# A change to a kernel

A Trainium2 kernel in Tile for eight cores. Each change is traced through the code before it is run; then its result is given, and at the end why.

## The inputs

From the reference program:

~~~python
kernel_name = 'mk_vit_tower_d1_tok_img1024_r4_1e1252'
~~~

The reference program's inputs, by name, type and shape, before any split over the cores:

~~~text
x: bfloat16 [8, 3, 256, 256]
L0_tok_scharr: bfloat16 [2, 1, 3, 3]
L0_attn_norm1_w: bfloat16 [256]
L0_attn_norm1_b: bfloat16 [256]
L0_attn_norm2_w: bfloat16 [256]
L0_attn_norm2_b: bfloat16 [256]
L0_attn_wq: bfloat16 [256, 256]
L0_attn_wk: bfloat16 [256, 256]
L0_attn_wv: bfloat16 [256, 256]
L0_attn_wo: bfloat16 [256, 256]
L0_attn_w1: bfloat16 [1024, 256]
L0_attn_b1: bfloat16 [1024]
L0_attn_w2: bfloat16 [256, 1024]
L0_attn_b2: bfloat16 [256]
L0_attn_ls1: bfloat16 [256]
L0_attn_ls2: bfloat16 [256]
L0_ffn_gate_w: bfloat16 [16, 256]
L0_ffn_w1: bfloat16 [16, 128, 256]
L0_ffn_w3: bfloat16 [16, 128, 256]
L0_ffn_w2: bfloat16 [16, 256, 128]
L0_ffn_sw1: bfloat16 [128, 256]
L0_ffn_sw3: bfloat16 [128, 256]
L0_ffn_sw2: bfloat16 [256, 128]
~~~

## The kernel

This version passes the check below.

~~~python
import numpy as np
from concourse import bass, mybir
F32 = mybir.dt.float32
F32R = mybir.dt.float32r
BF16 = mybir.dt.bfloat16
ALU = mybir.AluOpType
ACTF = mybir.ActivationFunctionType
AX = mybir.AxisListType
NEG = -1.0e30
EPS = 1e-5
GRAY = (0.2989, 0.587, 0.114)
def input_shard_spec():
    e8 = ("core_a", "core_b", "hbm")
    return {
        "x": (e8, None, None, None),
        "L0_attn_w1": (e8, None),
        "L0_attn_w2": (None, e8),
        "L0_ffn_w1": (e8, None, None),
        "L0_ffn_w3": (e8, None, None),
        "L0_ffn_w2": (e8, None, None),
    }
def _bf16(a):
    import ml_dtypes
    return np.ascontiguousarray(a).astype(ml_dtypes.bfloat16)
def _consts():
    p = np.arange(128)
    dst = p[:, None] - p[None, :]
    c = np.where((dst >= 0) & (dst < 125), 0.0, NEG)
    w = np.where(p[None, :] >= p[:, None] + 4, 0.0, NEG)
    inv = 1.0 / 10000.0 ** (np.arange(0, 16, 2, dtype=np.float32) / 16)
    fr = np.arange(256, dtype=np.float32)[:, None] * inv[None, :]
    emb = np.concatenate([fr, fr], axis=1)
    cos, sin = np.cos(emb), np.sin(emb)
    sgn = np.concatenate([-np.ones(8), np.ones(8)])
    cosT = np.tile(cos.T, (8, 1))
    sinT = np.tile((sin * sgn[None, :]).T, (8, 1))
    late = np.concatenate([w, c, w.T, c.T, cosT, sinT], axis=1)
    f = np.zeros((128, 26), np.float32)
    f[:, 0] = (p // 16) % 2 == 0
    f[:, 1] = (p // 16) % 2 == 1
    f[:, 2] = p % 32 == 16
    f[:, 3] = p % 32 == 0
    f[:, 4] = -0.5
    for dj in range(3):
        for ch in range(3):
            f[dj * 3 + ch, 8 + dj:26:3] = 0.5 * GRAY[ch]
            f[dj * 3 + ch, 6] = dj != 0
            f[dj * 3 + ch, 7] = dj != 2
    sel = np.kron(np.eye(8), np.ones((1, 128)))
    gs = []
    for g in GRAY:
        hi = float(_bf16(np.float32([g]))[0])
        gs += [hi, float(_bf16(np.float32([np.float32(g) - np.float32(hi)]))[0])]
    return _bf16(late), f, _bf16(sel), gs
class _InOrder:
    def __init__(self, tc, eng):
        self._tc, self._eng = tc, eng
    def __getattr__(self, name):
        f = getattr(self._eng, name)
        def call(*a, **k):
            r = f(*a, **k)
            return self._tc.keep_in_program_order(r)
        return call
def kernel(tc, ins, outs):
    nc = tc.nc
    ins = {k: v[tuple(slice(None) for _ in v.shape)] for k, v in ins.items()}
    out = outs[0][:, :, :]
    V, S, G, T = (_InOrder(tc, e) for e in (nc.vector, nc.scalar, nc.gpsimd, nc.tensor))
    GF = nc.gpsimd
    cl, cf, csel, gs = _consts()
    d_cl = nc.inline_tensor(cl, name="const_late")
    d_cf = nc.inline_tensor(cf, name="const_f")
    d_sel = nc.inline_tensor(csel, name="const_sel")
    x = ins["x"]
    grp = [list(range(8))]
    with (
        tc.sbuf_pool(name="sb", bufs=1) as sb,
        tc.sbuf_pool(name="rot", bufs=4) as rot,
        tc.psum_pool(name="ps", bufs=8) as psp,
        tc.tile_pool(name="dr", bufs=1, space=bass.MemoryType.DRAM) as drp,
    ):
        def st(name, shape, dt=BF16):
            return sb.tile(shape, dt, name=name)
        def bank(dt=F32):
            return psp.tile([128, 512 if dt in (F32, F32R) else 1024], dt, name="b", tag="b")
        xs = st("xs", [128, 3, 2, 256])
        xv = x.rearrange("b c (i p) w -> (b c) p i w", p=128)
        sch = ins["L0_tok_scharr"]
        scb = st("scb", [128, 18])
        xh = st("xh", [9, 2, 256])
        cF = st("cF", [128, 26], F32)
        cG = st("cG", [128, 6, 128])
        SP = _InOrder(tc, nc.sync)
        S.dma_start(out=scb[:], in_=bass.AP(sch.tensor, sch.offset, [[0, 128], [1, 18]]))
        S.preload_act_table(ACTF.Exp)
        SP.dma_start(out=xs[:, 0], in_=xv[0])
        SP.dma_start(out=xs[:, 1], in_=xv[1])
        SP.dma_start(out=xs[:, 2], in_=xv[2])
        SP.dma_start(out=cF[:], in_=d_cf[:, :])
        SP.dma_start(out=xh[:].rearrange("p r w -> p (r w)"),
                     in_=bass.AP(x.tensor, x.offset + 127 * 256 - 1, [[1, 3], [65536, 3], [1, 512]]))
        wq = st("wqn", [128, 4, 2, 256])
        def load_w(n):
            SP.dma_start(out=wq[:, n], in_=ins["L0_attn_" + ("wq", "wk", "wv", "wo")[n]].rearrange("(a p) d -> p a d", p=128))
        load_w(0)
        load_w(1)
        vec = st("vec", [8, 128])
        vec2 = st("vec2", [4, 128])
        vrow = {}
        def load_v(names):
            for n in names:
                r = len(vrow)
                vrow[n] = 2 * r
                t = vec[2 * r:2 * r + 2] if r < 4 else vec2[2 * r - 8:2 * r - 6]
                SP.dma_start(out=t, in_=ins["L0_attn_" + n].rearrange("(a p) -> a p", p=128))
        load_v(("norm1_w", "norm1_b", "ls1", "ls2"))
        load_w(2)
        sw = st("sw", [128, 3, 256])
        SP.dma_start(out=sw[:, 0], in_=ins["L0_ffn_sw1"][:, :])
        SP.dma_start(out=sw[:, 1], in_=ins["L0_ffn_sw3"][:, :])
        SP.dma_start(out=sw[:, 2].rearrange("p (a h) -> p a h", a=2),
                     in_=ins["L0_ffn_sw2"].rearrange("(a p) h -> p a h", p=128))
        gw = st("gw", [16, 256])
        SP.dma_start(out=gw[:], in_=ins["L0_ffn_gate_w"][:, :])
        mw = st("mw", [128, 2, 3, 256])
        SP.dma_start(out=mw[:, :, 0], in_=ins["L0_ffn_w1"].rearrange("e h d -> h e d"))
        SP.dma_start(out=mw[:, :, 1], in_=ins["L0_ffn_w3"].rearrange("e h d -> h e d"))
        for e in range(2):
            SP.dma_start(out=mw[:, e, 2].rearrange("p (a h) -> p a h", a=2),
                         in_=ins["L0_ffn_w2"][e].rearrange("(a p) h -> p a h", p=128))
        cL = st("cL", [128, 512 + 512])
        SP.dma_start(out=cL[:], in_=d_cl[:, :])
        fw1 = st("fw1", [128, 256])
        SP.dma_start(out=fw1[:], in_=ins["L0_attn_w1"][:, :])
        fw2 = st("fw2", [128, 2, 128])
        SP.dma_start(out=fw2[:], in_=ins["L0_attn_w2"].rearrange("(a p) f -> p a f", p=128))
        load_w(3)
        load_v(("norm2_w", "norm2_b"))
        zz = st("zz", [128, 256])
        sm4 = st("sm4", [128, 4, 128])
        gr = st("gr", [128, 2, 258], F32R)
        hb = st("hb", [9, 2, 2, 128], F32R)
        Mz = st("Mz", [128, 2, 2, 288])
        va = st("va", [128, 2, 16, 17])
        ones = st("ones", [1, 128])
        V.memset(zz[:], 0.0)
        V.memset(sm4[:], 0.0)
        V.memset(gr[:, :, 0:1].bitcast(F32), 0.0)
        V.memset(gr[:, :, 257:258].bitcast(F32), 0.0)
        V.memset(hb[:].bitcast(F32), 0.0)
        V.memset(va[:, :, :, 16:17], 1.0)
        V.memset(ones[:], 1.0)
        for k, off, val in ((0, 0, 1.0), (1, 1, 0.5), (2, 0, 0.5), (3, -1, 0.5)):
            G.affine_select(sm4[:, k], sm4[:, k], [[1, 128]], ALU.not_equal, val, base=-off, channel_multiplier=-1)
        ident = sm4[:, 0]
        b1r = st("b1r", [128, 128])
        brow = st("brow", [1, 2, 256])
        sel = st("sel", [128, 1024])
        xhm = st("xhm", [9, 2, 256], F32R)
        scf = st("scf", [128, 18], F32)
        for n in range(6):
            V.tensor_scalar(cG[:, n], ident, gs[n], None, ALU.mult)
        V.tensor_copy(scf[:], scb[:])
        bm = st("bm", [128, 6, 128], F32R)
        def spin(n):
            w_ = bank()
            for _ in range(n):
                T.matmul(w_[:, 0:256], zz[:, 0:128], zz[:], start=True, stop=True)
        def spinb(n, w_):
            for _ in range(n):
                T.matmul(w_[:, 0:256], zz[:, 0:128], zz[:], start=True, stop=True)
        spin(12)
        pgr = [bank(), bank()]
        for n in range(6):
            for i in range(2):
                T.matmul(pgr[i][:, 0:256], cG[:, n], xs[:, n // 2, i], start=n == 0, stop=n == 5)
        tmps = [st("bt%d" % q, [128, 128]) for q in range(6)]
        sc = lambda q, di: scf[:, (q // 3) * 9 + di * 3 + q % 3:(q // 3) * 9 + di * 3 + q % 3 + 1]
        for q in range(6):
            S.activation(tmps[q][:], sm4[:, 1], ACTF.Copy, scale=sc(q, 0))
        for i in range(2):
            S.copy(gr[:, i, 1:257], pgr[i][:, 0:256])
        def band(q, di):
            V.scalar_tensor_tensor(bm[:, q] if di == 2 else tmps[q][:], sm4[:, di + 1], sc(q, di), tmps[q][:], ALU.mult, ALU.add)
        hs = st("hs", [9, 18], F32)
        band(0, 1)
        band(1, 1)
        band(0, 2)
        band(2, 1)
        band(1, 2)
        V.tensor_tensor(hs[:], scb[0:9, :], cF[0:9, 8:26], ALU.mult)
        band(2, 2)
        with nc.allow_low_precision(reason="sums with one nonzero term"):
            for side, di, col in ((0, 2, 127), (1, 0, 0)):
                V.tensor_reduce(hb[:, side, :, col], hs[:].rearrange("p (o i j) -> p o i j", o=2, i=3)[:, :, di],
                                AX.X, ALU.add)
        for q in (3, 4):
            band(q, 1)
        for q in (3, 4):
            band(q, 2)
        V.memset(Mz[:], 0.0)
        tg = [st("tg%d" % k, [128, 128]) for k in range(2)]
        for k in range(2):
            G.tensor_scalar(tg[k][:], sm4[:, k + 2], sc(5, k + 1), None, ALU.mult)
        G.tensor_tensor(tg[0][:], tg[0][:], tg[1][:], ALU.add)
        G.tensor_tensor(bm[:, 5], tg[0][:], tmps[5][:], ALU.add)
        G.tensor_copy(xhm[:], xh[:])
        G.tensor_scalar(xhm[:, :, 0:1], xh[:, :, 0:1], cF[0:9, 6:7], None, ALU.mult)
        G.tensor_scalar(xhm[:, :, 255:256], xh[:, :, 255:256], cF[0:9, 7:8], None, ALU.mult)
        G.memset(b1r[:], 0.0)
        G.memset(sel[:], 0.0)
        G.dma_start(out=b1r[0:8], in_=ins["L0_attn_b1"].rearrange("(a p) -> a p", p=128))
        G.dma_start(out=brow[:, 0], in_=ins["L0_attn_b2"].rearrange("(a d) -> a d", a=1))
        G.dma_start(out=brow[:, 1], in_=ins["L0_attn_ls2"].rearrange("(a d) -> a d", a=1))
        G.dma_start(out=sel[0:8], in_=d_sel[:, :])
        eb = [bank() for _ in range(2)]
        ecol = lambda i, o: eb[i][:, o * 256:o * 256 + 256]
        wT = st("wT", [128, 4, 2, 256])
        wR = st("wR", [128, 2, 2, 256])
        def wtrans(n0, ns=2):
            wp = bank(BF16)
            for n in range(ns):
                for k in range(2):
                    for a in range(2):
                        T.transpose(wp[:, n * 512 + k * 256 + a * 128:n * 512 + k * 256 + a * 128 + 128],
                                    wq[:, n0 + n, a, k * 128:k * 128 + 128], ident)
            return wp
        def convmm(q, i):
            T.matmul(ecol(i, q // 3), bm[:, q], gr[:, i, q % 3:q % 3 + 256], start=q == 0, stop=True, skip_group_check=True)
        wqk = wtrans(0)
        S.copy(wT[:, 0:2].rearrange("p n k e -> p (n k e)"), wqk[:])
        identr = st("identr", [128, 128], F32R)
        V.tensor_copy(identr[:], ident)
        for q in range(3):
            for i in range(2):
                convmm(q, i)
        for i in range(2):
            for o in range(2):
                T.matmul(ecol(i, o), hb[:, i, o], xhm[:, 1 - i], start=False, stop=True, skip_group_check=True)
            for q in range(3, 6):
                convmm(q, i)
        wpv = wtrans(2, 1)
        h = st("h", [128, 2, 256], F32)
        ab = st("ab", [128, 2, 2, 256], F32)
        xin = st("xin", [128, 2, 256], F32R)
        xn = st("xn", [128, 2, 256])
        for i, o in ((0, 0), (0, 1), (1, 0), (1, 1)):
            S.activation(ab[:, i, o], ecol(i, o), ACTF.Abs)
        def bn(src, name):
            b = st("bn" + name, [128, 6], F32)
            V.bn_stats(b[:], src)
            return b
        def aggr(b, name):
            mv = st("mv" + name, [128, 2], F32)
            V.bn_aggr(mv[:], b[:])
            return mv
        def rpow(eng, dst, src, n):
            eng.tensor_tensor(dst, src, cF[:, 4:5].to_broadcast([128, n]), ALU.pow)
        def rstd(b, name):
            return rstd2(aggr(b, name), name)
        def rstd2(mv, name):
            ve = st("ve" + name, [128, 1], F32)
            r_ = st("r" + name, [128, 1], F32)
            V.tensor_scalar(ve[:], mv[:, 1:2], EPS, None, ALU.add)
            rpow(GF, r_[:], ve[:], 1)
            return mv, r_
        rr, mvs, ves = [], [], []
        def outer(i):
            mv = aggr(bns[i], "o%d" % i)
            ve = st("veo%d" % i, [128, 2], F32)
            r_ = st("rro%d" % i, [128, 2], F32)
            V.tensor_scalar(ve[:, 1:2], mv[:, 1:2], 1.0 + EPS, EPS * EPS, ALU.mult, ALU.add)
            V.tensor_scalar(ve[:, 0:1], mv[:, 1:2], EPS, None, ALU.add)
            rpow(G, r_[:, 1:2], ve[:, 1:2], 1)
            mvs.append(mv)
            ves.append(ve)
            rr.append(r_)
        V.tensor_tensor(h[:, 0], ab[:, 0, 0], ab[:, 0, 1], ALU.add)
        bns = [bn(h[:, 0], "0")]
        V.tensor_tensor(h[:, 1], ab[:, 1, 0], ab[:, 1, 1], ALU.add)
        outer(0)
        bns.append(bn(h[:, 1], "1"))
        outer(1)
        for i in range(2):
            rpow(G, rr[i][:, 0:1], ves[i][:, 0:1], 1)
        for i in range(2):
            G.tensor_scalar(xin[:, i], h[:, i], mvs[i][:, 0:1], rr[i][:, 0:1], ALU.subtract, ALU.mult)
        vecT = st("vecT", [128, 12], F32)
        def vtrans(src, r0, n):
            vp = bank(BF16)
            T.transpose(vp[:, 0:n], src[:], ident[0:n, 0:n])
            S.copy(vecT[:, r0:r0 + n], vp[:, 0:n])
        vtrans(vec, 0, 8)
        vc = lambda k, j: vecT[:, vrow[k] + j:vrow[k] + j + 1]
        def xnorm(i):
            V.tensor_scalar(xn[:, i], h[:, i], mvs[i][:, 0:1], rr[i][:, 1:2], ALU.subtract, ALU.mult)
        src = wqk[:].rearrange("p (h two e) -> p h two e", two=2, e=8)
        dst = wR[:].rearrange("p n k (h two e) -> p (n k h) two e", two=2, e=8)
        S.copy(dst[:, :, 0], src[:, :, 1])
        S.copy(dst[:, :, 1], src[:, :, 0])
        S.copy(wT[:, 2].rearrange("p k e -> p (k e)"), wpv[:, 0:512])
        swT = st("swT", [128, 768])
        gwT = st("gwT", [128, 2, 16], F32R)
        spin(5)
        sp = bank(BF16)
        for m in range(3):
            for dk in range(2):
                T.transpose(sp[:, m * 256 + dk * 128:m * 256 + dk * 128 + 128],
                            sw[:, m, dk * 128:dk * 128 + 128], ident)
        for dk in range(2):
            T.transpose(sp[:, 768 + dk * 16:768 + dk * 16 + 16], gw[:, dk * 128:dk * 128 + 128], ident[0:16, 0:16])
        S.copy(swT[:], sp[:, 0:768])
        ml = st("ml", [128, 2, 768])
        def mtrans(e):
            mp = bank(BF16)
            for m in range(3):
                for dk in range(2):
                    T.transpose(mp[:, m * 256 + dk * 128:m * 256 + dk * 128 + 128],
                                mw[:, e, m, dk * 128:dk * 128 + 128], ident)
            return mp
        mp0 = mtrans(0)
        S.copy(ml[:, 0], mp0[:, 0:768])
        mp1 = mtrans(1)
        xnorm(0)
        mWC = cL[:, 0:256]
        mC = cL[:, 128:256]
        mWCt = cL[:, 256:512]
        mCt = cL[:, 384:512]
        h1 = st("h1", [128, 2, 256])
        q0 = st("q0", [128, 2, 2, 256])
        kt = st("kt", [128, 2, 2, 256])
        tsl = [slice(0, 128), slice(128, 256)]
        def tr2(src, idm=None, dt=BF16):
            p = bank(dt)
            for dk in range(2):
                T.transpose(p[:, dk * 128:dk * 128 + 128], src[:, dk * 128:dk * 128 + 128], ident if idm is None else idm)
            return p
        def affine_v(p, dst, i, wk, bk):
            for dk in range(2):
                V.tensor_scalar(dst[:, dk, tsl[i]], p[:, dk * 128:dk * 128 + 128], vc(wk, dk), vc(bk, dk), ALU.mult, ALU.add)
        def qkmm(i):
            pb = [bank(), bank()]
            for u, wsrc in enumerate((wT, wR)):
                for n in range(2):
                    for et in range(2):
                        for dk in range(2):
                            c = (n * 2 + et) * 128
                            T.matmul(pb[u][:, c:c + 128], wsrc[:, n, dk, et * 128:et * 128 + 128], h1[:, dk, tsl[i]],
                                     start=dk == 0, stop=dk == 1)
            return pb
        def rope(i, pb):
            b3 = [128, 4, 128]
            ta = rot.tile(b3, BF16, name="ropa", tag="ropa")
            tb = rot.tile(b3, BF16, name="ropb", tag="ropb")
            qk = rot.tile(b3, BF16, name="qk", tag="qk")
            v4 = lambda t: t[:].rearrange("p (a t) -> p a t", a=4)
            V.tensor_tensor(ta[:], v4(pb[0]), cL[:, 512:768][:, tsl[i]].unsqueeze(1).to_broadcast(b3), ALU.mult)
            V.tensor_tensor(tb[:], v4(pb[1]), cL[:, 768:1024][:, tsl[i]].unsqueeze(1).to_broadcast(b3), ALU.mult)
            V.tensor_tensor(qk[:], ta[:], tb[:], ALU.add)
            for par in range(2):
                V.tensor_scalar(q0[:, :, par, tsl[i]], qk[:, 0:2], cF[:, par:par + 1], None, ALU.mult)
            for par in range(2):
                S.activation(kt[:, :, par, tsl[i]], qk[:, 2:4], ACTF.Identity, bias=cF[:, 2 + par:3 + par],
                             scale=cF[:, par:par + 1])
        def vmm(i, pv):
            for dk in range(2):
                T.matmul(pv[:, i * 256:i * 256 + 256], h1[:, dk, tsl[i]], wT[:, 2, dk], start=i == 0 and dk == 0, stop=True,
                         skip_group_check=True)
        def vcopy(i, pv):
            S.copy(va[:, i, :, 0:16], pv[:, i * 256:i * 256 + 256].rearrange("p (h e) -> p h e", e=16))
        p0 = tr2(xn[:, 0])
        affine_v(p0, h1, 0, "norm1_w", "norm1_b")
        xnorm(1)
        p1_ = tr2(xn[:, 1])
        pb0 = qkmm(0)
        for dk in range(2):
            S.activation(h1[:, dk, tsl[1]], p1_[:, dk * 128:dk * 128 + 128], ACTF.Identity, bias=vc("norm1_b", dk),
                         scale=vc("norm1_w", dk))
        S.copy(gwT[:].rearrange("p k e -> p (k e)"), sp[:, 768:800])
        S.copy(ml[:, 1], mp1[:, 0:768])
        for a in range(2):
            V.tensor_scalar(fw2[:, a], fw2[:, a], vc("ls2", a), None, ALU.mult)
        fl = st("fl", [128, 512])
        fp = bank(BF16)
        for dk in range(2):
            T.transpose(fp[:, dk * 128:dk * 128 + 128], fw1[:, dk * 128:dk * 128 + 128], ident)
            T.transpose(fp[:, 256 + dk * 128:256 + dk * 128 + 128], fw2[:, dk], ident)
        pb1 = qkmm(1)
        S.copy(fl[:], fp[:, 0:512])
        for a in range(2):
            V.tensor_scalar(wq[:, 3, a], wq[:, 3, a], vc("ls1", a), None, ALU.mult)
        rope(0, pb0)
        fall = st("fall", [128, 8, 512])
        mall = st("mall", [128, 8, 1536])
        b2l = st("b2l", [1, 256])
        GF.tensor_tensor(b2l[:], brow[:, 0], brow[:, 1], ALU.mult)
        at = st("at", [128, 2, 256])
        qm = st("qm", [128, 2, 2, 256])
        def mm1(o_, l, r_, first=False):
            T.matmul(o_, l, r_, start=first, stop=True, skip_group_check=True)
        def mview(i):
            return Mz[:, i, :, 16:272].rearrange("p e (a j r) -> p e j a r", a=2, j=4)[:, :, :, :, 0]
        def masks(bk, i, m):
            for j in range(len(bk)):
                w_ = m.shape[1]
                mm1(bk[j][:].rearrange("p (h s) -> p h s", s=w_), ident, m.unsqueeze(1).to_broadcast([128, 512 // w_, w_]))
        def pass1(i, ets, sb_, js=range(4)):
            ts = slice(i * 128, i * 128 + 128)
            nb = i + 1
            n = 0
            for et in ets:
                for par in range(2):
                    for j in js:
                        rows = slice(32 * j, 32 * j + 32)
                        mm1(sb_[j][:, n:n + 128 * nb], q0[rows, et, par, ts], kt[rows, et, par, 0:128 * nb], n == 0)
                    n += 128 * nb
            masks([sb_[j] for j in js], i, mWC if i else mC)
            return sb_
        def rowmax(i, ets, sb_, js):
            for j in js:
                o_ = mview(i)[:, :, j] if i == 0 else mview(i)[:, ets[0], j]
                src = sb_[j][:].rearrange("p (h s) -> p h s", s=128 * (i + 1))
                if i == 0:
                    src = src.rearrange("p (e a) s -> p e a s", e=2)
                V.tensor_reduce(o_, src, AX.X, ALU.max, negate=True)
        def shiftq(i, ets, mb, full=False):
            sl = [(et, par) for et in ets for par in range(2)]
            if full:
                for n, (et, par) in enumerate(sl):
                    mm1(mb[:, n * 128:n * 128 + 128], ident, q0[:, et, par, tsl[i]], n == 0)
            for n, (et, par) in enumerate(sl):
                mm1(mb[:, n * 128:n * 128 + 128], Mz[:, i, et, par * 144:par * 144 + 128], ident, n == 0 and not full)
        def addq(i, ets, mb, full=False):
            e0, e1 = ets[0], ets[-1] + 1
            d, m_ = qm[:, e0:e1, :, tsl[i]], mb[:, 0:256 * len(ets)].rearrange("p (e a t) -> p e a t", a=2, t=128)
            if full:
                S.copy(d, m_)
            else:
                V.tensor_tensor(d, m_, q0[:, e0:e1, :, tsl[i]], ALU.add)
        def scoreT(i, ets, qb, js=range(4)):
            ts = slice(i * 128, i * 128 + 128)
            n = 0
            for et in ets:
                for par in range(2):
                    for blk in range(i + 1):
                        for j in js:
                            rows = slice(32 * j, 32 * j + 32)
                            mm1(qb[j][:, n:n + 128], kt[rows, et, par, blk * 128:blk * 128 + 128], qm[rows, et, par, ts], n == 0)
                        n += 128
        pt = {k: st("pt%d%d" % k, [128, 4, 512]) for k in ((0, 0), (1, 0), (1, 1))}
        def expT(i, ets, qb, j):
            masks([qb[j]], i, mWCt if i else mCt)
            expo(i, ets, qb, j)
        def expo(i, ets, qb, j):
            S.activation(pt[i, ets[0]][:, j], qb[j][:], ACTF.Exp, scale=0.25)
        def pvmm(i, ets, po):
            nb = i + 1
            p_ = pt[i, ets[0]]
            for n, et in enumerate(ets):
                for j in range(4):
                    for par in range(2):
                        hd = n * 8 + j * 2 + par
                        for blk in range(nb):
                            c = ((n * 2 + par) * nb + blk) * 128
                            T.matmul(po[:, hd * 17:hd * 17 + 17], p_[:, j, c:c + 128], va[:, blk, et * 8 + j * 2 + par],
                                     start=blk == 0, stop=blk == nb - 1)
        def anorm(i, ets, po):
            nh = 8 * len(ets)
            pr = po[:, 0:nh * 17].rearrange("p (h e) -> p h e", e=17)
            rc = rot.tile([128, 16, 1], F32, name="rc", tag="rc")
            V.reciprocal(rc[:, 0:nh], pr[:, :, 16:17])
            yield
            e0 = ets[0] * 128
            V.tensor_tensor(at[:, i, e0:e0 + nh * 16].rearrange("p (h e) -> p h e", e=16), pr[:, :, 0:16],
                            rc[:, 0:nh].to_broadcast([128, nh, 16]), ALU.mult)
            yield
        aT = st("aT", [128, 2, 256])
        hx = st("hx", [128, 2, 256], F32R)
        xn2 = st("xn2", [128, 2, 256])
        h2 = st("h2", [128, 2, 256])
        gf = st("gf", [128, 2, 1024])
        hp = st("hp", [128, 2, 256], F32)
        def wo_tr(i, k, p):
            T.transpose(p[:, k * 64:k * 64 + 64].bitcast(BF16), at[:, i, k * 128:k * 128 + 128], ident)
        def wo_cp(i, p):
            (S.copy if i else V.tensor_copy)(aT[:, :, tsl[i]], p[:, 0:128].bitcast(BF16).rearrange("p (k t) -> p k t", k=2))
        def wo_mm(i, pw):
            for k in range(2):
                T.matmul(pw[:, 0:256], aT[:, k, tsl[i]], wT[:, 3, k], start=False, stop=k == 1)
        def wo_in(i, pw):
            T.matmul(pw[:, 0:256], identr[:], xin[:, i], start=True, stop=False)
        def resid(i, pw):
            b_ = bn(pw[:, 0:256], "2%d" % i)
            yield
            mv = aggr(b_, "2%d" % i)
            yield
            yield rstd2(mv, "2%d" % i)
        def hsum(i, pw):
            V.tensor_tensor(hx[:, i], pw[:, 0:256], h[:, i], ALU.add)
        def xnorm2(i, pw, mr):
            V.tensor_scalar(xn2[:, i], pw[:, 0:256], mr[0][:, 0:1], mr[1][:], ALU.subtract, ALU.mult)
        def ffn_bias(pf):
            for half in range(2):
                T.matmul(pf[half][:], b1r[:], sel[:, half * 512:half * 512 + 512], start=True, stop=True, skip_group_check=True)
        def tr2n(i, p):
            for dk in range(2):
                T.transpose(p[:, dk * 64:dk * 64 + 64].bitcast(BF16), xn2[:, i, dk * 128:dk * 128 + 128], ident)
            return p[:, 0:128].bitcast(BF16)
        def ffn_up(i, pf):
            for half in range(2):
                for z in range(4):
                    r = half * 4 + z
                    for dk in range(2):
                        mm1(pf[half][:, z * 128:z * 128 + 128], fall[:, r, dk * 128:dk * 128 + 128], h2[:, dk, tsl[i]])
        def gelu(i, pf):
            for half in range(2):
                S.activation(gf[:, i, half * 512:half * 512 + 512], pf[half][:], ACTF.Gelu)
        def ffn_down(i, half, pf2):
            if half == 0:
                T.matmul(pf2[:, 0:256], identr[:], hx[:, i], start=True, stop=False)
                T.matmul(pf2[:, 0:256], ones[:], b2l[:], start=False, stop=False)
            for r in range(4 * half, 4 * half + 4):
                T.matmul(pf2[:, 0:256], gf[:, i, r * 128:r * 128 + 128], fall[:, r, 256:512], start=False, stop=r == 7)
        xT = st("xT", [128, 2, 256])
        xTr = st("xTr", [128, 2, 256], F32R)
        cbs = st("cbs", [128, 2, 2048])
        PIECES = ((0, 0, 256), (1, 0, 256))
        res = [st("res%d" % k, [128, c1 - c0]) for k, (i, c0, c1) in enumerate(PIECES)]
        def ln3a(i, pf2):
            return rstd(bn(pf2[:, 0:256], "3%d" % i), "3%d" % i)
        def hcopy(i, pf2):
            S.copy(hp[:, i], pf2[:, 0:256])
        def xnorm3(i, pf2, mr):
            mv, r_ = mr
            xf = rot.tile([128, 256], F32R, name="xf", tag="xf")
            V.tensor_scalar(xf[:], pf2[:, 0:256], mv[:, 0:1], r_[:], ALU.subtract, ALU.mult)
            return xf
        def xtr(i, xf, p):
            for dk in range(2):
                T.transpose(p[:, dk * 128:dk * 128 + 128].bitcast(F32R), xf[:, dk * 128:dk * 128 + 128], identr[:])
            V.tensor_copy(xT[:, :, tsl[i]], p[:, 0:256].rearrange("p (k t) -> p k t", k=2))
        def xtr_r(i, p):
            S.copy(xTr[:, :, tsl[i]], p[:, 0:256].rearrange("p (k t) -> p k t", k=2))
        def gmm(i, pg):
            for dk in range(2):
                mm1(pg[:, i * 16:i * 16 + 16], xTr[:, dk, tsl[i]], gwT[:, dk], i == 0 and dk == 0)
        def gate(i, pg):
            f16 = lambda n, dt=F32, w=16: st(n + str(i), [128, w], dt)
            v8, lx, th, dn, ex, sm, cb = f16("v8", w=8), f16("lx"), f16("th"), f16("dn"), f16("ex"), f16("sm", w=1), f16("cb", BF16)
            L = pg[:, i * 16:i * 16 + 16]
            V.max(v8[:], L)
            yield cb
            V.tensor_scalar(lx[:], L, v8[:, 0:1], None, ALU.subtract)
            S.activation(th[:], lx[:], ACTF.Tanh, scale=0.5)
            yield cb
            V.tensor_scalar(dn[:], th[:], -1.0, 1.0, ALU.mult, ALU.add)
            yield cb
            V.reciprocal(dn[:], dn[:])
            yield cb
            V.scalar_tensor_tensor(ex[:], th[:], 1.0, dn[:], ALU.add, ALU.mult)
            yield cb
            V.scalar_tensor_tensor(ex[:], L, v8[:, 3:4], ex[:], ALU.is_ge, ALU.mult, accum_out=sm[:])
            yield cb
            V.reciprocal(sm[:], sm[:])
            yield cb
            V.tensor_scalar(cb[:], ex[:], sm[:], None, ALU.mult)
            yield cb
        def wexp(q):
            return [swT[:]] if q < 0 else [mall[:, 2 * q + z // 2, (z % 2) * 768:(z % 2) * 768 + 768] for z in range(4)]
        def up_begin(i, q, nb):
            if q < 0:
                b_ = nb()
                return [b_[:, 0:128], b_[:, 128:256]]
            return [nb()[:], nb()[:]]
        def up_half(i, q, ph, u):
            for z, w_ in enumerate(wexp(q)):
                for dk in range(2):
                    mm1(ph[u][:, z * 128:z * 128 + 128], w_[:, u * 256 + dk * 128:u * 256 + dk * 128 + 128],
                        xT[:, dk, tsl[i]], z == 0 and dk == 0 and (q >= 0 or u == 0))
        def silu(i, q, ph):
            n = 128 if q < 0 else 512
            si = rot.tile([128, 512], BF16, name="si", tag="si")
            S.activation(si[:, 0:n], ph[0], ACTF.Silu)
            return si
        def act(i, q):
            n = 128 if q < 0 else 512
            return st("ac%d_%d" % (i, q + 1), [128, n])
        def glu(i, q, ph, si):
            ac = act(i, q)
            V.tensor_tensor(ac[:], ph[1], si[:, 0:128 if q < 0 else 512], ALU.mult)
            return ac
        dcb = [drp.tile([16, 128], BF16, name="dcb%d" % i) for i in range(2)]
        scb_ = [st("cbT%d" % i, [16, 128]) for i in range(2)]
        def spread(i, cb, p):
            pv = p[0:16, 256 + i * 64:256 + i * 64 + 64].bitcast(BF16)
            T.transpose(pv, cb[:], ident)
            S.copy(scb_[i][:], pv)
            SP.dma_start(out=dcb[i][:], in_=scb_[i][:])
            for hf in range(2):
                src = dcb[i][8 * hf:8 * hf + 8, :]
                SP.dma_start(out=cbs[:, i, hf * 1024:hf * 1024 + 1024],
                             in_=src.rearrange("e t -> (e t)").unsqueeze(0).to_broadcast([128, 1024]))
        def weigh(i, q, ac):
            V.tensor_tensor(ac[:], ac[:], cbs[:, i, q * 512:q * 512 + 512], ALU.mult)
        def down(i, q, ac, acc, first=False, c0=0, c1=256):
            for z, w_ in enumerate(wexp(q)):
                mm1(acc[:, i * 256 + c0:i * 256 + c1], ac[:, z * 128:z * 128 + 128], w_[:, 512 + c0:512 + c1], first and z == 0)
        def finish(i, acc, res, c0=0, c1=256):
            V.tensor_tensor(res[:], acc[:, i * 256 + c0:i * 256 + c1], hp[:, i, c0:c1], ALU.add)
        both = (0, 1)
        pv = bank()
        vmm(0, pv)
        vmm(1, pv)
        wpo = wtrans(3, 1)
        sb0 = [bank() for _ in range(4)]
        vtrans(vec2, 8, 4)
        vcopy(0, pv)
        vcopy(1, pv)
        S.copy(wT[:, 3].rearrange("p k e -> p (k e)"), wpo[:, 0:512])
        pass1(0, both, sb0)
        rope(1, pb1)
        with tc.collective(replica_groups=grp, shared_outs=[fall[:], mall[:]], sems=2) as cc:
            s0, s1 = cc.sems
            i0 = cc.remote_dma_broadcast_einops(fall[:], fl[:], remote_sem=s0, repeat="R p f -> S p R f")
            i1 = cc.remote_dma_broadcast_einops(mall[:], ml[:].rearrange("p e f -> p (e f)"), remote_sem=s1,
                                                repeat="R p f -> S p R f")
            cc.wait_inc(s0, i0, acquire=[fall[:]])
            cc.wait_inc(s1, i1, acquire=[mall[:]])
        R = [bank() for _ in range(8)]
        B = [R[0], R[3], R[6], R[7], R[4], R[2], R[1], R[5]]
        e0, e1 = (0,), (1,)
        sb10 = [B[0], B[6], B[5], B[1]]
        qb0 = [B[4], B[7], B[2], B[3]]
        rowmax(0, both, sb0, range(4))
        pass1(1, e0, sb10)
        shiftq(0, both, B[4], True)
        addq(0, both, B[4], True)
        rowmax(1, e0, sb10, range(4))
        scoreT(0, both, qb0)
        for j in range(4):
            expT(0, both, qb0, j)
        shiftq(1, e0, B[4])
        sb11 = sb10
        pass1(1, e1, sb11, (0, 1))
        addq(1, e0, B[4])
        rowmax(1, e1, sb11, (0, 1))
        pass1(1, e1, sb11, (2, 3))
        rowmax(1, e1, sb11, (2, 3))
        qb10 = [B[7], B[2], B[3], B[4]]
        scoreT(1, e0, qb10)
        for j in range(4):
            expT(1, e0, qb10, j)
        B = [B[5], B[0], B[1], B[6], B[4], B[2], B[7], B[3]]
        shiftq(1, e1, B[1])
        addq(1, e1, B[1])
        qb11 = [B[3], B[0], B[6], B[5]]
        pvmm(0, both, B[2])
        an0 = anorm(0, both, B[2])
        next(an0)
        next(an0)
        scoreT(1, e1, qb11)
        expT(1, e1, qb11, 0)
        expT(1, e1, qb11, 1)
        expT(1, e1, qb11, 2)
        wo_tr(0, 0, B[7])
        wo_tr(0, 1, B[7])
        wo_cp(0, B[7])
        expT(1, e1, qb11, 3)
        wo_in(0, B[4])
        wo_mm(0, B[4])
        pvmm(1, e0, B[1])
        an1 = anorm(1, e0, B[1])
        rs0 = resid(0, B[4])
        next(rs0)
        next(an1)
        next(rs0)
        next(an1)
        mr0 = next(rs0)
        hsum(0, B[4])
        pf0, pf1 = [B[3], B[0]], [B[6], B[5]]
        ffn_bias(pf0)
        pvmm(1, e1, B[2])
        wo_tr(1, 0, B[7])
        S.preload_act_table(ACTF.Gelu)
        wo_in(1, B[1])
        ffn_bias(pf1)
        an1 = anorm(1, e1, B[2])
        next(an1)
        next(an1)
        xnorm2(0, B[4], mr0)
        wo_tr(1, 1, B[7])
        wo_cp(1, B[7])
        pn0 = tr2n(0, B[4])
        wo_mm(1, B[1])
        affine_v(pn0, h2, 0, "norm2_w", "norm2_b")
        rs1 = resid(1, B[1])
        next(rs1)
        next(rs1)
        mr1 = next(rs1)
        ffn_up(0, pf0)
        gelu(0, pf0)
        hsum(1, B[1])
        ffn_down(0, 0, B[2])
        xnorm2(1, B[1], mr1)
        pn1 = tr2n(1, B[4])
        affine_v(pn1, h2, 1, "norm2_w", "norm2_b")
        ffn_down(0, 1, B[2])
        mg0 = ln3a(0, B[2])
        ffn_up(1, pf1)
        gelu(1, pf1)
        S.preload_act_table(ACTF.Silu)
        xf0 = xnorm3(0, B[2], mg0)
        ffn_down(1, 0, B[7])
        ffn_down(1, 1, B[7])
        xtr(0, xf0, B[1])
        xtr_r(0, B[1])
        acc, misc = B[2], B[4]
        ring = [B[3], B[0], B[5], B[6], B[1], B[7]]
        turn = iter(range(10 ** 6))
        nb = lambda: ring[next(turn) % len(ring)]
        A, U, Z = {}, {}, {}
        def go_up(i, q, mid=None):
            ph = U[i, q] = up_begin(i, q, nb)
            up_half(i, q, ph, 0)
            if mid:
                mid()
            up_half(i, q, ph, 1)
        def go_silu(i, q):
            Z[i, q] = silu(i, q, U[i, q])
        def go_glu(i, q):
            A[i, q] = glu(i, q, U[i, q], Z[i, q])
        mg1 = ln3a(1, B[7])
        go_up(0, -1)
        gmm(0, misc)
        g0 = gate(0, misc)
        next(g0)
        next(g0)
        go_silu(0, -1)
        xf1 = xnorm3(1, B[7], mg1)
        go_up(0, 0)
        go_silu(0, 0)
        hcopy(0, B[2])
        hcopy(1, B[7])
        go_glu(0, -1)
        next(g0)
        next(g0)
        go_up(0, 1)
        ptr = nb()
        xtr(1, xf1, ptr)
        xtr_r(1, ptr)
        go_silu(0, 1)
        for _ in range(4):
            cb0 = next(g0)
        go_glu(0, 0)
        go_up(0, 2)
        spread(0, cb0, acc)
        go_glu(0, 1)
        gmm(1, misc)
        go_silu(0, 2)
        g1 = gate(1, misc)
        next(g1)
        next(g1)
        go_glu(0, 2)
        go_up(0, 3)
        go_silu(0, 3)
        for _ in range(4):
            next(g1)
        go_up(1, -1)
        go_silu(1, -1)
        next(g1)
        cb1 = next(g1)
        go_glu(0, 3)
        go_up(1, 0)
        go_silu(1, 0)
        go_glu(1, -1)
        go_glu(1, 0)
        spread(1, cb1, acc)
        go_up(1, 1)
        go_silu(1, 1)
        go_up(1, 2)
        go_silu(1, 2)
        for q in range(4):
            weigh(0, q, A[0, q])
        go_glu(1, 1)
        go_glu(1, 2)
        for q in (-1, 0, 1, 2, 3):
            down(0, q, A[0, q], acc, q < 0)
        go_up(1, 3)
        go_silu(1, 3)
        finish(0, acc, res[0])
        for q in range(3):
            weigh(1, q, A[1, q])
        go_glu(1, 3)
        weigh(1, 3, A[1, 3])
        for q in (-1, 0, 1, 2, 3):
            down(1, q, A[1, q], acc)
        finish(1, acc, res[1])
        ev = [st("ev%d" % k, [128, 8, c1 - c0]) for k, (i, c0, c1) in enumerate(PIECES)]
        with tc.collective(replica_groups=grp, shared_outs=[e[:] for e in ev], sems=2) as cc:
            inc = [cc.remote_dma_broadcast_einops(ev[k][:], res[k][:], remote_sem=cc.sems[k], repeat="R p f -> S p R f")
                   for k in range(2)]
            for k in range(2):
                cc.wait_inc(cc.sems[k], inc[k], acquire=[ev[k][:]])
        ov = out.rearrange("b (i p) d -> p b i d", p=128)
        SP.dma_start(out=ov[:, 0:4, 0], in_=ev[0][:, 0:4])
        G.dma_start(out=ov[:, 4:8, 0], in_=ev[0][:, 4:8])
        SP.dma_start(out=ov[:, :, 1], in_=ev[1][:])
~~~

## The check

Each version is built for the chip and then run in the instruction-level simulator with its race detector on. The run must end, and the outputs must be finite and agree with the reference within bounds. A version can fail by a data race, a semaphore race, a deadlock, NaN or inf, wrong values, a read of memory that it has not written, or a refusal by the build. The simulator fills memory that was never written with NaN and refuses most reads of bytes that still belong to an earlier tile. Tile gives a tile its slot at its first write; tiles of one tag take their slots in the order in which the code first writes them, while other ready work may be reordered; a deadlock over slots is found when the kernel is built.

## Change 1, to the kernel above

~~~diff
--- before.py
+++ after.py
@@ -104,16 +104,18 @@
             SP.dma_start(out=wq[:, n], in_=ins["L0_attn_" + ("wq", "wk", "wv", "wo")[n]].rearrange("(a p) d -> p a d", p=128))
         load_w(0)
         load_w(1)
-        vec = st("vec", [8, 128])
-        vec2 = st("vec2", [4, 128])
+        vec = st("vec", [4, 128])
+        nrm = st("nrm", [128, 4, 256])
         vrow = {}
-        def load_v(names):
-            for n in names:
-                r = len(vrow)
-                vrow[n] = 2 * r
-                t = vec[2 * r:2 * r + 2] if r < 4 else vec2[2 * r - 8:2 * r - 6]
-                SP.dma_start(out=t, in_=ins["L0_attn_" + n].rearrange("(a p) -> a p", p=128))
-        load_v(("norm1_w", "norm1_b", "ls1", "ls2"))
+        def load_n(k, n):
+            a = ins["L0_attn_" + n]
+            SP.dma_start(out=nrm[:, k], in_=bass.AP(a.tensor, a.offset, [[0, 128], [1, 256]]))
+        load_n(0, "norm1_w")
+        load_n(1, "norm1_b")
+        for n in ("ls1", "ls2"):
+            r = len(vrow)
+            vrow[n] = 2 * r
+            SP.dma_start(out=vec[2 * r:2 * r + 2], in_=ins["L0_attn_" + n].rearrange("(a p) -> a p", p=128))
         load_w(2)
         sw = st("sw", [128, 3, 256])
         SP.dma_start(out=sw[:, 0], in_=ins["L0_ffn_sw1"][:, :])
@@ -122,20 +124,21 @@
                      in_=ins["L0_ffn_sw2"].rearrange("(a p) h -> p a h", p=128))
         gw = st("gw", [16, 256])
         SP.dma_start(out=gw[:], in_=ins["L0_ffn_gate_w"][:, :])
+        cL = st("cL", [128, 512 + 512])
+        SP.dma_start(out=cL[:], in_=d_cl[:, :])
         mw = st("mw", [128, 2, 3, 256])
         SP.dma_start(out=mw[:, :, 0], in_=ins["L0_ffn_w1"].rearrange("e h d -> h e d"))
         SP.dma_start(out=mw[:, :, 1], in_=ins["L0_ffn_w3"].rearrange("e h d -> h e d"))
         for e in range(2):
             SP.dma_start(out=mw[:, e, 2].rearrange("p (a h) -> p a h", a=2),
                          in_=ins["L0_ffn_w2"][e].rearrange("(a p) h -> p a h", p=128))
-        cL = st("cL", [128, 512 + 512])
-        SP.dma_start(out=cL[:], in_=d_cl[:, :])
         fw1 = st("fw1", [128, 256])
         SP.dma_start(out=fw1[:], in_=ins["L0_attn_w1"][:, :])
         fw2 = st("fw2", [128, 2, 128])
         SP.dma_start(out=fw2[:], in_=ins["L0_attn_w2"].rearrange("(a p) f -> p a f", p=128))
         load_w(3)
-        load_v(("norm2_w", "norm2_b"))
+        load_n(2, "norm2_w")
+        load_n(3, "norm2_b")
         zz = st("zz", [128, 256])
         sm4 = st("sm4", [128, 4, 128])
         gr = st("gr", [128, 2, 258], F32R)
@@ -209,12 +212,8 @@
         G.tensor_scalar(xhm[:, :, 255:256], xh[:, :, 255:256], cF[0:9, 7:8], None, ALU.mult)
         G.memset(b1r[:], 0.0)
         G.memset(sel[:], 0.0)
-        G.dma_start(out=b1r[0:8], in_=ins["L0_attn_b1"].rearrange("(a p) -> a p", p=128))
-        G.dma_start(out=brow[:, 0], in_=ins["L0_attn_b2"].rearrange("(a d) -> a d", a=1))
-        G.dma_start(out=brow[:, 1], in_=ins["L0_attn_ls2"].rearrange("(a d) -> a d", a=1))
-        G.dma_start(out=sel[0:8], in_=d_sel[:, :])
-        eb = [bank() for _ in range(2)]
-        ecol = lambda i, o: eb[i][:, o * 256:o * 256 + 256]
+        eb = [bank() for _ in range(4)]
+        ecol = lambda i, o: eb[2 * i + o][:, 0:256]
         wT = st("wT", [128, 4, 2, 256])
         wR = st("wR", [128, 2, 2, 256])
         def wtrans(n0, ns=2):
@@ -225,20 +224,18 @@
                         T.transpose(wp[:, n * 512 + k * 256 + a * 128:n * 512 + k * 256 + a * 128 + 128],
                                     wq[:, n0 + n, a, k * 128:k * 128 + 128], ident)
             return wp
-        def convmm(q, i):
-            T.matmul(ecol(i, q // 3), bm[:, q], gr[:, i, q % 3:q % 3 + 256], start=q == 0, stop=True, skip_group_check=True)
         wqk = wtrans(0)
         S.copy(wT[:, 0:2].rearrange("p n k e -> p (n k e)"), wqk[:])
         identr = st("identr", [128, 128], F32R)
         V.tensor_copy(identr[:], ident)
-        for q in range(3):
-            for i in range(2):
-                convmm(q, i)
         for i in range(2):
-            for o in range(2):
+            for q in (0, 1, 2, 5, 3, 4) if i == 0 else range(6):
+                if q == 3 and i:
+                    T.matmul(ecol(i, 0), hb[:, i, 0], xhm[:, 1 - i], start=False, stop=True, skip_group_check=True)
+                T.matmul(ecol(i, q // 3), bm[:, q], gr[:, i, q % 3:q % 3 + 256],
+                         start=q == (0, 5 if i == 0 else 3)[q // 3], stop=True, skip_group_check=True)
+            for o in range(i, 2):
                 T.matmul(ecol(i, o), hb[:, i, o], xhm[:, 1 - i], start=False, stop=True, skip_group_check=True)
-            for q in range(3, 6):
-                convmm(q, i)
         wpv = wtrans(2, 1)
         h = st("h", [128, 2, 256], F32)
         ab = st("ab", [128, 2, 2, 256], F32)
@@ -254,46 +251,60 @@
             mv = st("mv" + name, [128, 2], F32)
             V.bn_aggr(mv[:], b[:])
             return mv
-        def rpow(eng, dst, src, n):
-            eng.tensor_tensor(dst, src, cF[:, 4:5].to_broadcast([128, n]), ALU.pow)
+        def rpow(eng, dst, ve):
+            eng.tensor_tensor(dst, ve, cF[:, 4:5], ALU.pow)
         def rstd(b, name):
             return rstd2(aggr(b, name), name)
         def rstd2(mv, name):
             ve = st("ve" + name, [128, 1], F32)
             r_ = st("r" + name, [128, 1], F32)
             V.tensor_scalar(ve[:], mv[:, 1:2], EPS, None, ALU.add)
-            rpow(GF, r_[:], ve[:], 1)
+            rpow(GF, r_[:], ve[:])
             return mv, r_
-        rr, mvs, ves = [], [], []
+        rr, rs, mvs, xt = [], [], [], []
+        n4 = lambda k: nrm[:, k]
         def outer(i):
             mv = aggr(bns[i], "o%d" % i)
-            ve = st("veo%d" % i, [128, 2], F32)
-            r_ = st("rro%d" % i, [128, 2], F32)
-            V.tensor_scalar(ve[:, 1:2], mv[:, 1:2], 1.0 + EPS, EPS * EPS, ALU.mult, ALU.add)
-            V.tensor_scalar(ve[:, 0:1], mv[:, 1:2], EPS, None, ALU.add)
-            rpow(G, r_[:, 1:2], ve[:, 1:2], 1)
+            ve = st("veo%d" % i, [128, 1], F32)
+            rr.append(st("rro%d" % i, [128, 1], F32))
+            rs.append(st("rso%d" % i, [128, 1], F32))
+            V.tensor_scalar(ve[:], mv[:, 1:2], 1.0 + EPS, EPS * EPS, ALU.mult, ALU.add)
+            rpow(G, rr[i][:], ve[:])
             mvs.append(mv)
-            ves.append(ve)
-            rr.append(r_)
+        def weighed(i, src, mv, k, name):
+            t = rot.tile([128, 256], F32, name=name, tag="xt")
+            V.scalar_tensor_tensor(t[:], src, mv[:, 0:1], n4(k), ALU.subtract, ALU.mult)
+            return t
+        def xnorm(i):
+            V.scalar_tensor_tensor(xn[:, i], xt[i][:], rr[i][:], n4(1), ALU.mult, ALU.add)
         V.tensor_tensor(h[:, 0], ab[:, 0, 0], ab[:, 0, 1], ALU.add)
         bns = [bn(h[:, 0], "0")]
+        outer(0)
         V.tensor_tensor(h[:, 1], ab[:, 1, 0], ab[:, 1, 1], ALU.add)
-        outer(0)
+        xt.append(weighed(0, h[:, 0], mvs[0], 0, "xt0"))
+        xnorm(0)
         bns.append(bn(h[:, 1], "1"))
         outer(1)
+        xt.append(weighed(1, h[:, 1], mvs[1], 0, "xt1"))
         for i in range(2):
-            rpow(G, rr[i][:, 0:1], ves[i][:, 0:1], 1)
+            ve = st("veq%d" % i, [128, 1], F32)
+            V.tensor_scalar(ve[:], mvs[i][:, 1:2], EPS, None, ALU.add)
+            rpow(G, rs[i][:], ve[:])
+        G.dma_start(out=b1r[0:8], in_=ins["L0_attn_b1"].rearrange("(a p) -> a p", p=128))
+        G.dma_start(out=brow[:, 0], in_=ins["L0_attn_b2"].rearrange("(a d) -> a d", a=1))
+        G.dma_start(out=brow[:, 1], in_=ins["L0_attn_ls2"].rearrange("(a d) -> a d", a=1))
+        G.dma_start(out=sel[0:8], in_=d_sel[:, :])
         for i in range(2):
-            G.tensor_scalar(xin[:, i], h[:, i], mvs[i][:, 0:1], rr[i][:, 0:1], ALU.subtract, ALU.mult)
-        vecT = st("vecT", [128, 12], F32)
+            G.tensor_scalar(xin[:, i], h[:, i], mvs[i][:, 0:1], rs[i][:], ALU.subtract, ALU.mult)
+        b2l = st("b2l", [1, 256])
+        G.tensor_tensor(b2l[:], brow[:, 0], brow[:, 1], ALU.mult)
+        vecT = st("vecT", [128, 4], F32)
         def vtrans(src, r0, n):
             vp = bank(BF16)
             T.transpose(vp[:, 0:n], src[:], ident[0:n, 0:n])
             S.copy(vecT[:, r0:r0 + n], vp[:, 0:n])
-        vtrans(vec, 0, 8)
+        vtrans(vec, 0, 4)
         vc = lambda k, j: vecT[:, vrow[k] + j:vrow[k] + j + 1]
-        def xnorm(i):
-            V.tensor_scalar(xn[:, i], h[:, i], mvs[i][:, 0:1], rr[i][:, 1:2], ALU.subtract, ALU.mult)
         src = wqk[:].rearrange("p (h two e) -> p h two e", two=2, e=8)
         dst = wR[:].rearrange("p n k (h two e) -> p (n k h) two e", two=2, e=8)
         S.copy(dst[:, :, 0], src[:, :, 1])
@@ -318,10 +329,6 @@
                     T.transpose(mp[:, m * 256 + dk * 128:m * 256 + dk * 128 + 128],
                                 mw[:, e, m, dk * 128:dk * 128 + 128], ident)
             return mp
-        mp0 = mtrans(0)
-        S.copy(ml[:, 0], mp0[:, 0:768])
-        mp1 = mtrans(1)
-        xnorm(0)
         mWC = cL[:, 0:256]
         mC = cL[:, 128:256]
         mWCt = cL[:, 256:512]
@@ -335,9 +342,8 @@
             for dk in range(2):
                 T.transpose(p[:, dk * 128:dk * 128 + 128], src[:, dk * 128:dk * 128 + 128], ident if idm is None else idm)
             return p
-        def affine_v(p, dst, i, wk, bk):
-            for dk in range(2):
-                V.tensor_scalar(dst[:, dk, tsl[i]], p[:, dk * 128:dk * 128 + 128], vc(wk, dk), vc(bk, dk), ALU.mult, ALU.add)
+        def copy2(eng, p, dst, i):
+            eng(dst[:, :, tsl[i]], p[:, 0:256].rearrange("p (k t) -> p k t", k=2))
         def qkmm(i):
             pb = [bank(), bank()]
             for u, wsrc in enumerate((wT, wR)):
@@ -369,15 +375,14 @@
         def vcopy(i, pv):
             S.copy(va[:, i, :, 0:16], pv[:, i * 256:i * 256 + 256].rearrange("p (h e) -> p h e", e=16))
         p0 = tr2(xn[:, 0])
-        affine_v(p0, h1, 0, "norm1_w", "norm1_b")
+        copy2(V.tensor_copy, p0, h1, 0)
         xnorm(1)
+        pb0 = qkmm(0)
         p1_ = tr2(xn[:, 1])
-        pb0 = qkmm(0)
-        for dk in range(2):
-            S.activation(h1[:, dk, tsl[1]], p1_[:, dk * 128:dk * 128 + 128], ACTF.Identity, bias=vc("norm1_b", dk),
-                         scale=vc("norm1_w", dk))
+        mp0 = mtrans(0)
+        copy2(S.copy, p1_, h1, 1)
         S.copy(gwT[:].rearrange("p k e -> p (k e)"), sp[:, 768:800])
-        S.copy(ml[:, 1], mp1[:, 0:768])
+        S.copy(ml[:, 0], mp0[:, 0:768])
         for a in range(2):
             V.tensor_scalar(fw2[:, a], fw2[:, a], vc("ls2", a), None, ALU.mult)
         fl = st("fl", [128, 512])
@@ -386,14 +391,14 @@
             T.transpose(fp[:, dk * 128:dk * 128 + 128], fw1[:, dk * 128:dk * 128 + 128], ident)
             T.transpose(fp[:, 256 + dk * 128:256 + dk * 128 + 128], fw2[:, dk], ident)
         pb1 = qkmm(1)
+        mp1 = mtrans(1)
         S.copy(fl[:], fp[:, 0:512])
         for a in range(2):
             V.tensor_scalar(wq[:, 3, a], wq[:, 3, a], vc("ls1", a), None, ALU.mult)
         rope(0, pb0)
+        S.copy(ml[:, 1], mp1[:, 0:768])
         fall = st("fall", [128, 8, 512])
         mall = st("mall", [128, 8, 1536])
-        b2l = st("b2l", [1, 256])
-        GF.tensor_tensor(b2l[:], brow[:, 0], brow[:, 1], ALU.mult)
         at = st("at", [128, 2, 256])
         qm = st("qm", [128, 2, 2, 256])
         def mm1(o_, l, r_, first=False):
@@ -497,8 +502,10 @@
             yield rstd2(mv, "2%d" % i)
         def hsum(i, pw):
             V.tensor_tensor(hx[:, i], pw[:, 0:256], h[:, i], ALU.add)
-        def xnorm2(i, pw, mr):
-            V.tensor_scalar(xn2[:, i], pw[:, 0:256], mr[0][:, 0:1], mr[1][:], ALU.subtract, ALU.mult)
+        def xw2(i, pw, mv):
+            return weighed(i, pw[:, 0:256], mv, 2, "xw%d" % i)
+        def xnorm2(i, t, mr):
+            V.scalar_tensor_tensor(xn2[:, i], t[:], mr[1][:], n4(3), ALU.mult, ALU.add)
         def ffn_bias(pf):
             for half in range(2):
                 T.matmul(pf[half][:], b1r[:], sel[:, half * 512:half * 512 + 512], start=True, stop=True, skip_group_check=True)
@@ -613,7 +620,6 @@
         vmm(1, pv)
         wpo = wtrans(3, 1)
         sb0 = [bank() for _ in range(4)]
-        vtrans(vec2, 8, 4)
         vcopy(0, pv)
         vcopy(1, pv)
         S.copy(wT[:, 3].rearrange("p k e -> p (k e)"), wpo[:, 0:512])
@@ -676,6 +682,7 @@
         next(rs0)
         next(an1)
         mr0 = next(rs0)
+        xw0 = xw2(0, B[4], mr0[0])
         hsum(0, B[4])
         pf0, pf1 = [B[3], B[0]], [B[6], B[5]]
         ffn_bias(pf0)
@@ -687,23 +694,24 @@
         an1 = anorm(1, e1, B[2])
         next(an1)
         next(an1)
-        xnorm2(0, B[4], mr0)
+        xnorm2(0, xw0, mr0)
         wo_tr(1, 1, B[7])
         wo_cp(1, B[7])
         pn0 = tr2n(0, B[4])
         wo_mm(1, B[1])
-        affine_v(pn0, h2, 0, "norm2_w", "norm2_b")
+        copy2(V.tensor_copy, pn0, h2, 0)
         rs1 = resid(1, B[1])
         next(rs1)
         next(rs1)
         mr1 = next(rs1)
+        xw1 = xw2(1, B[1], mr1[0])
         ffn_up(0, pf0)
         gelu(0, pf0)
         hsum(1, B[1])
         ffn_down(0, 0, B[2])
-        xnorm2(1, B[1], mr1)
+        xnorm2(1, xw1, mr1)
         pn1 = tr2n(1, B[4])
-        affine_v(pn1, h2, 1, "norm2_w", "norm2_b")
+        copy2(V.tensor_copy, pn1, h2, 1)
         ffn_down(0, 1, B[2])
         mg0 = ln3a(0, B[2])
         ffn_up(1, pf1)
~~~

### Trace

1. Hunks in order.
- Loads: `vec` shrinks to [4,128], `vec2` goes, `nrm` [128,4,256] bf16 holds four norm rows broadcast over partitions; `vrow` keeps only ls1 and ls2.
- The `cL` load moves ahead of the `mw` loads; norm2 loads go to `nrm`.
- The four G DMAs leave their place; `eb` becomes four banks, `ecol` one bank per (i, o).
- The convolution loop is reordered with new start flags.
- Norm block: `rpow` loses its broadcast; `outer` splits `rr`/`rs`; `weighed` (rot tag "xt") and a new `xnorm`; G DMAs and `b2l` land here; `vecT` is [128,4].
- `mtrans(0)`, `mtrans(1)` and the copies to `ml` move; `copy2` replaces `affine_v`; `qkmm(0)` precedes `p1_`.
- The second layer norm uses `xw2` and a new `xnorm2`; `vtrans(vec2, 8, 4)` goes.

2. Vector loads. ls1 has r=0 and fills `vec[0:2]`; ls2 has r=1 and fills `vec[2:4]`. `vtrans(vec, 0, 4)` transposes [4,128] with `ident[0:4, 0:4]` and writes vecT 0..3. `vc("ls2", 1)` reads column 3, and `vc("ls1", 0)` column 0. Does any `vc("norm…")` survive? The uses were the `affine_v` calls and the S.activation on `h1`, all removed. Closed by the diff.

3. `nrm`. `[[0, 128], [1, 256]]` reads 256 elements per partition; the old `(a p)` rearrange with two rows of 128 gives the same length. The dtype matches, since `vec` was bf16 and an SP load cannot cast. Partition comes from dim 0 on the SBUF side. Slots 0 to 3 are norm1_w, norm1_b, norm2_w, norm2_b, and the readers use `n4(0)`, `n4(1)`, 2 and 3. All are written before use under that name.

4. Convolution flags. For i=0, q runs 0,1,2,5,3,4. Start holds for q=0 (bank eb0) and, since `(0, 5)[1]` is 5, for q=5 (eb1). q=3 and 4 then accumulate, and `range(0, 2)` adds hb for o=0 and 1. For i=1, start holds at q=0 (eb2) and q=3 (eb3); the q==3 branch first adds hb for o=0, after q=0..2, and `range(1, 2)` adds o=1 at the end. Each bank gets three bands and one halo, exactly once. Each start clears the bits of its own bank only, as the Trainium skill's PSUM page describes, and every tile holds one group, so no partial sum is lost.

5. Is there a slot cycle with two more banks? First writes are: spin (1), pgr (2,3), wqk (4), eb0..3 (5..8), wpv, vp, spin(5), sp. At eb3 eight slots suffice even if none were returned. wpv takes the spin's slot, which has no reader pending. vp and spin(5) take the pgr slots, freed by `S.copy(gr…)`, which stands earlier on S than the wqk copy. sp takes eb0's slot or another, freed by Abs, which needs only earlier T work. wqk's last readers are the two S copies to `wR`, behind the vecT copy, whose transpose is already earlier on T. No cycle.

6. Later slots. p0, pb0 (two), p1_, mp0, fp, pb1 (two), mp1, pv, wpo, sb0 (four). S runs copy2 p1_, gwT, ml 0, fl, kt of rope 0, ml 1, vcopy twice, wT 3. At mp1 the needed live ones are pb0, fp, pb1, mp1 (six), with sp, p1_ and mp0 freed by S work that needs only earlier T. pv and wpo make eight. sb0 needs four: fp by `S.copy(fl…)`, pb0 by rope 0, mp1 by its copy to ml 1; all read data that T wrote before pv. V runs p0's copy, xnorm 1, the fw2 and wq scalings, rope 0, so nothing waits on sb0. The R banks come after rope 1 and rowmax as before, with one tile (the vec2 transpose) fewer. Closed.

7. Norm arithmetic. Old: (h−m)·r, rounded, then ·w + b after the transpose. New: `weighed` gives (h−m)·w in F32, `xnorm` gives t·r + b. Here w and b vary along the free axis before the transpose, which is right for [token, feature]. `rr` has the old column 1 (variance·(1+EPS)+EPS²), `rs` the old column 0, and `xin` uses `rs`. The right power goes to each reader.

8. Order on V: h0 add, bn 0, `outer(0)`, h1 add, weighed 0, xnorm 0, bn 1, `outer(1)`. `outer(0)` reads `bns[0]`, which exists; `mvs` and `rr` are appended before weighed and xnorm read them. xnorm 0 waits for G's pow. G before it holds the xhm and b1r/sel work, dependent on DMAs and earlier V results only; the pow needs `ve`, earlier on V. No cycle. The wait of V on G is a tile dependency, so tracked.

9. Operand rules. `scalar_tensor_tensor` takes F32 SBUF or PSUM, an F32 [128,1] scalar and bf16 `nrm`. `xw2` has just one PSUM input. All SBUF inputs start at partition 0, so the Vector page's quadrant warning is not met. `rpow` on G has three [128,1] SBUF operands; n was always 1, so the broadcast changed nothing.

10. Tag "xt": xt0, xt1, xw0, xw1 are four tiles on four bufs, each written before read. Growth is about 6 KiB; big items are mall 24 KiB, pt 12 KiB, ac 10 KiB, and fall, cbs and ev at 8 KiB each, far from the limit.

11. G DMAs. The b1r and sel loads still follow their memsets, tracked as overlapping writes; `b2l` reads `brow` after its two loads, waiting on their completion through tile dependencies. `ffn_bias` and `ffn_down` read much later. `b2l` is allocated once, under the same name.

12. `copy2`. `p[:, 0:256]` viewed as [128,2,128] goes to `dst[:, :, tsl[i]]`, the same shape. For `pn0` the operand is already a bf16 view of 256 elements, holding dk 0 and dk 1 in order. h1 and h2 columns match the old layout.

13. Second norm. `xw0` reads B[4] after bn and before `tr2n(0, B[4])` rewrites it; `hsum` also stands before. `xw1` reads B[1] before the later `xtr`. `mr0[0]` is `mv`, since `rstd2` returns `(mv, r_)`. xnorm2 reads only SBUF, so earlier release of the bank is sound.

14. `ml`. Both halves are copied before the broadcast of `ml` in the code; the moved copies stay ahead of `tc.collective`, and semaphores are untouched.

15. Weighing: no fault was found. The riskiest item is the four `eb` banks with the moved transposes; `start=q == (0, 5 if i == 0 else 3)[q // 3]` and the slot counts close it. The forecast is a pass, with remaining doubt in builder behaviour over slots.

Verdict before the run: it passes the check (chance of passing: 90 in 100).

### Result

The version passed the check.

## Why change 1 passed

A near version read memory that it had not written, or went out of bounds:

~~~text
concourse.bass_interp.WorkerFailure: Worker process crashed during simulation: 3 (exit code 1), 4 (exit code 1)
Worker 3 raised RuntimeError: Attempt to read data for sbuf tensor ml_364 (id: 67) accessed memory that's partially uninitialized
(The other workers' errors are in this exception's `raised`, and on stderr.)
~~~

From that version to this one:

~~~diff
--- before.py
+++ after.py
@@ -397,4 +397,5 @@
             V.tensor_scalar(wq[:, 3, a], wq[:, 3, a], vc("ls1", a), None, ALU.mult)
         rope(0, pb0)
+        S.copy(ml[:, 1], mp1[:, 0:768])
         fall = st("fall", [128, 8, 512])
         mall = st("mall", [128, 8, 1536])
~~~

The change removes both early copies into `ml`: `S.copy(ml[:, 0], mp0[:, 0:768])` and `S.copy(ml[:, 1], mp1[:, 0:768])` leave their old places. It must put both back before the broadcast whose source is `ml[:].rearrange("p e f -> p (e f)")`, all 1536 columns. The new code writes half 0 after the `gwT` copy and half 1 after `rope(0, pb0)`, so both halves have a writer earlier in the code than `tc.collective`, and Tile's tracked dependency makes the send wait for them.

The near version differs only in lacking `S.copy(ml[:, 1], mp1[:, 0:768])` after `rope(0, pb0)`. There `mtrans(1)` still fills the PSUM tile `mp1`, but nothing moves it to `ml[:, 1]`; columns 768 to 1535 of the source stay unwritten. The message says exactly this: a read of `ml_364` met memory that is "partially uninitialized". It names the tensor, not the reading instruction; the broadcast is the only printed reader of `ml`.

The deciding rule, that a version can fail by a read of bytes never written, comes from the check and the message; that both halves are sent comes from the code.

On a chip. No chip run of this version is shown, and a pass in the simulator leaves that open.

The trace in hindsight. Step 14 decided it: it states that both halves of `ml` are copied before the broadcast, which is the one thing the near version breaks, though it quotes neither line. Step 15 instead named the four `eb` banks as the riskiest place; that was a ranking, and the slot counts in steps 5 and 6 held.

One false step: step 10 gives `ac` as 10 KiB. For each `i` there is one tile of 128 and four of 512 bf16 elements, 4352 bytes per partition, so the ten tiles take 8704 bytes, or 8.5 KiB; the figure is too high and does not touch the verdict. Step 8 is incomplete: G's earlier work also holds the sum into `bm[:, 5]`, which reads `tmps[5]` from S, though that write stands early on S and makes no cycle. Step 9's "n was always 1, so the broadcast changed nothing" stands on recount, since the old `rpow` calls all pass 1.

The pass settles the slot doubt in step 15 for the build, the new start flags in step 4 for the simulator, and the operand forms of `rpow` and `scalar_tensor_tensor`. Step 10's sum was partial, with "about 6 KiB" of growth and no total formed.

To carry over. When a change moves the copies that fill a buffer later sent whole by a broadcast, match each removed copy with its new one and check that together they still cover every column of the source before the send.
